# A change to a kernel

A Trainium2 kernel in raw Bass for eight cores. Each change is traced through the code before it is run; then its result is given, and at the end why.

## The inputs

From the reference program:

~~~python
kernel_name = 'mk_prb_d1_jaxref_2048_6a91f2'
def setup_inputs(seed: int = 0):
    np.random.seed(seed)
    _w = jnp.asarray
    def _L0_attn_setup():
        import jax, jax.numpy as jnp
        import numpy as np
        DIM = 2048
        N_HEADS = 32
        N_KV_HEADS = 8
        ROPE_THETA = 10000.0
        def _rope(x, theta):
            B, N, H, D = x.shape
            freq = theta ** (-(jnp.arange(D // 2, dtype=jnp.float32) * (2.0 / D)))
            phase = jnp.arange(N, dtype=jnp.float32)[:, None] * freq[None, :]
            c = jnp.cos(phase)[None, :, None, :]
            s = jnp.sin(phase)[None, :, None, :]
            x0, x1 = (x[..., 0::2], x[..., 1::2])
            return jnp.stack([x0 * c - x1 * s, x0 * s + x1 * c], axis=-1).reshape(B, N, H, D)
        key = jax.random.key(seed)
        k0, k1, k2, k3, k4 = jax.random.split(key, 5)
        B, N = (2, 1024)
        kv_dim = DIM // (N_HEADS // N_KV_HEADS)
        return {'x': jax.random.normal(k0, (B, N, DIM), jnp.float32), 'wq': jax.random.normal(k1, (DIM, DIM), jnp.float32) * 0.02, 'wk': jax.random.normal(k2, (DIM, kv_dim), jnp.float32) * 0.02, 'wv': jax.random.normal(k3, (DIM, kv_dim), jnp.float32) * 0.02, 'wo': jax.random.normal(k4, (DIM, DIM), jnp.float32) * 0.02}
    _L0_attn_in = _L0_attn_setup()
    def _L0_ffn_setup():
        import jax, jax.numpy as jnp
        import numpy as np
        EPS = 1e-05
        def _quant_weight(w):
            scale = jnp.mean(jnp.abs(w)) + EPS
            wq = jnp.clip(jnp.round(w / scale), -1.0, 1.0)
            return (wq, scale)
        def _quant_act(x):
            s = jnp.max(jnp.abs(x), axis=-1, keepdims=True) / 127.0 + EPS
            xq = jnp.clip(jnp.round(x / s), -128.0, 127.0)
            return (xq, s)
        def _qlinear(x, w):
            wq, ws = _quant_weight(w)
            xq, xs = _quant_act(x)
            y = jnp.einsum('bsi,oi->bso', xq, wq)
            return y * xs * ws
        key = jax.random.key(seed)
        k1, k2, k3, k4 = jax.random.split(key, 4)
        H, I = (2048, 8192)
        x = jax.random.normal(k1, (4, 4096, H), dtype=jnp.float32)
        w_gate = jax.random.normal(k2, (I, H), dtype=jnp.float32) * (1.0 / np.sqrt(H))
        w_up = jax.random.normal(k3, (I, H), dtype=jnp.float32) * (1.0 / np.sqrt(H))
        w_down = jax.random.normal(k4, (H, I), dtype=jnp.float32) * (1.0 / np.sqrt(I))
        return {'x': x, 'w_gate': w_gate, 'w_up': w_up, 'w_down': w_down}
    _L0_ffn_in = _L0_ffn_setup()
    _d = {
        "L0_attn_x": _L0_attn_in["x"],
        "L0_attn_wq": _L0_attn_in["wq"],
        "L0_attn_wk": _L0_attn_in["wk"],
        "L0_attn_wv": _L0_attn_in["wv"],
        "L0_attn_wo": _L0_attn_in["wo"],
        "L0_ffn_w_gate": _L0_ffn_in["w_gate"],
        "L0_ffn_w_up": _L0_ffn_in["w_up"],
        "L0_ffn_w_down": _L0_ffn_in["w_down"],
    }
    _x0 = _d["L0_attn_x"]
    _d["L0_attn_x"] = jax.random.normal(jax.random.fold_in(jax.random.key(seed), 1), (8, 2048, 2048), dtype=_x0.dtype)
    del _x0
    return _d
~~~

## The kernel

This version passes the check below. Parts that the changes do not touch are left out, as marked.

~~~python
import numpy as np
import ml_dtypes
import concourse.bass as bass
import concourse.mybir as mybir
from concourse.bass_utils import run_bass_kernel_spmd
F32 = mybir.dt.float32
BF16 = mybir.dt.bfloat16
F16 = mybir.dt.float16
F8 = mybir.dt.float8e4
AF = mybir.ActivationFunctionType
ALU = mybir.AluOpType
AXX = mybir.AxisListType.X
T = 2048
D = 2048
KV = 512
I = 8192
NH = 32
NKV = 8
NT = 16
NP = 4
NU = NT * NP
DC = 16
ICN = 64
MAGIC = float(np.float32(1.5 * 2.0 ** 23))
NEG = -1.0e30
WN = float(2048 * 8192)
_NC_CACHE = {}
def n_max(u):
    return u // NP + 1
def key_block(u, s):
    return u // NP if s == 0 else s - 1
ST0 = [sum(n_max(v) for v in range(u)) for u in range(NU + 1)]
PRE_N = [0, 0, 1, 1, 1, 1, 2, 2, 2, 2, 3, 3, 3, 3, 4, 4]
PRE0 = [sum(PRE_N[v // NP] for v in range(u)) for u in range(NU + 1)]
def pre_at(u, s):
    i = u // NP
    return sum(1 for c in range(PRE_N[i]) if (c + 1) * (i + 1) // (PRE_N[i] + 1) == s)
BLK = [(u, s) for u in range(NU) for s in range(n_max(u))]
NB = len(BLK)
def max_count(t):
    if t < 0:
        return 2
    u, s = BLK[t]
    nx = n_max(u + 1) if u + 1 < NU else 0
    return min(ST0[min(u + 3, NU)], ST0[u + 1] + -(-(s + 1) * nx // n_max(u)) + 2, NB)
def weighted_count(t):
    if t < 0:
        return 0
    u, s = BLK[t]
    return max(ST0[u] + s - 1 - (1 if s == 2 else 0), 0)
def maxima_of(t):
    return BLK[max_count(t - 1):max_count(t)]
def weighted_of(t):
    return BLK[weighted_count(t - 1):weighted_count(t)]
def last_maxima(t):
    return [v for v, s in maxima_of(t) if s == n_max(v) - 1] if t >= 0 else []
def last_weighted(t):
    return [v for v, s in weighted_of(t) if s == n_max(v) - 1] if t >= 0 else []
def side_step(u):
    return min(n_max(u) - 1, max(1, n_max(u) // 2))
def key_flip(u):
    i, p = u // NP, u % NP
    return i + 1 < NT and p == (1 if i == 0 else 2)
def ring_uses():
    n = {}
    def use(*key):
        n[key] = len(n)
    for half in range(2):
        use("xt", 0, half)
    for half in range(2):
        use("xq", 0, half)
    use("k", 0)
    use("q", 0)
    use("v", 0)
    use("q", 1)
    use("q", 2)
    use("kt", 0)
    use("qt", 0)
    use("qt", 1)
    use("qt", 2)
    for v in range(2):
        use("max", v, 0)
        use("sh", v)
    for t, (u, s) in enumerate(BLK):
        i, p = u // NP, u % NP
        for v, b in maxima_of(t):
            use("max", v, b)
        use("exp", u, s)
        if s == 0 and u + 3 < NU:
            use("q", u + 3)
        if s == side_step(u) and i + 1 < NT:
            if p == 0:
                use("xt", i + 1, 0)
                use("xt", i + 1, 1)
            elif p == 1:
                use("k", i + 1)
            elif p == 2:
                use("xq", i + 1, 0)
                use("xq", i + 1, 1)
            else:
                use("v", i + 1)
        if s == n_max(u) - 1:
            if key_flip(u):
                use("kt", i + 1)
            if u + 3 < NU:
                use("qt", u + 3)
        for v in last_maxima(t - 1):
            use("sh", v)
    return n
def rope_uses():
    r = {("k", 0): 0, ("q", 0): 1, ("q", 1): 2, ("q", 2): 3}
    for u in range(NU):
        if u + 3 < NU:
            r["q", u + 3] = len(r)
        if u % NP == 1 and u // NP + 1 < NT:
            r["k", u // NP + 1] = len(r)
    return r
RING = ring_uses()
ROPE = rope_uses()
ROPE_KEY = {r: key for key, r in ROPE.items()}
NS = 64
SWEEPS = ("a1", "b", "a6", "c5", "a7", "c3", "a4")
WFORM = {"a1": 0, "b": 2, "a6": 5, "c5": 4, "a7": 6, "c3": 1, "a4": 3}
XFORM = {"a1": 3, "b": 4, "a6": 1, "c5": 0, "a7": 2, "c3": 5, "a4": 6}
HSWEEPS = ("a1", "d4", "b", "a6", "c5", "a7", "c3")
HFORM = {"d4": 3, "a1": 0, "b": 2, "a6": 5, "c5": 4, "a7": 6, "c3": 7}
DFORM = {"d4": 1, "a1": 0, "b": 2, "a6": 5, "c5": 4, "a7": 6, "c3": 3}
def pieces():
    at = {}
    for st in range(NS):
        if st + 1 < NS:
            for k in range(4):
                at["w", st + 1, k] = len(at)
        for k in range(2):
            at["d", st, k] = len(at)
    return at
PIECE = pieces()
def build_nc():
    nc = bass.Bass("TRN2", target_bir_lowering=False)
    x_d = nc.dram_tensor("x", [T, D], F32, kind="ExternalInput")
    wq_d = nc.dram_tensor("wq", [D, D], F32, kind="ExternalInput")
    wk_d = nc.dram_tensor("wk", [D, KV], F32, kind="ExternalInput")
    wv_d = nc.dram_tensor("wv", [D, KV], F32, kind="ExternalInput")
    wo_d = nc.dram_tensor("wo", [D, D], F32, kind="ExternalInput")
    wg_d = nc.dram_tensor("wgT", [D, I], F32, kind="ExternalInput")
    wu_d = nc.dram_tensor("wuT", [D, I], F32, kind="ExternalInput")
    wd_d = nc.dram_tensor("wdT", [I, D], F32, kind="ExternalInput")
    cs_d = nc.dram_tensor("cs", [128, NT * 96], F32, kind="ExternalInput")
    mask_d = nc.dram_tensor("mask", [128, 128], BF16, kind="ExternalInput")
    pm_d = nc.dram_tensor("maskT", [128, 128], BF16, kind="ExternalInput")
    bm_d = nc.dram_tensor("maskrow", [128, 512], BF16, kind="ExternalInput")
    id_d = nc.dram_tensor("ident", [128, 128], BF16, kind="ExternalInput")
    idf_d = nc.dram_tensor("identf", [128, 128], F32, kind="ExternalInput")
    y_d = nc.dram_tensor("y", [T, D], F32, kind="ExternalOutput")
    xqT_d = nc.dram_tensor("xqT_s", [128, DC * T], F16, kind="Internal")
    aT_d = nc.dram_tensor("aT_s", [128, NT * D], BF16, kind="Internal")
    h_d = nc.dram_tensor("h_s", [128, ICN * T], F32, kind="Internal")
    wdq_d = nc.dram_tensor("wdq_s", [128, 2 * 7 * 32 * 512], F8, kind="Internal")
    parts_d = nc.dram_tensor("parts_s", [1, 256], F32, kind="Internal")
    partd_d = nc.dram_tensor("partd_s", [1, 128], F32, kind="Internal")
    sx_d = nc.dram_tensor("sx_s", [1, T], F32, kind="Internal")
    f_d = nc.dram_tensor("f_s", [1, T], F32, kind="Internal")
    A = nc.alloc_sbuf_tensor
    arena = A("arena", [128, 104192], BF16)
    def at(off, n, dt):
        ap = arena[:, off // 2:off // 2 + n * 4 // 2 if dt == F32 else off // 2 + (n if dt != F8 else n // 2)]
        return ap if dt == BF16 else ap.bitcast(dt)
    wbig = at(0, 32 * 1024, BF16)
    wpre4 = at(145408, 4 * 1024, F32)
# ... lines 170 to 206 left out
    pT = tuple(at(171008 + 2048 * k, 1024, BF16) for k in range(4))
    sh = (at(179200, 512, BF16), at(194816, 512, BF16))
    msh = (at(180224, 128, BF16), at(180480, 128, BF16))
    linv = at(180736, 512, F32)
# ... lines 211 to 245 left out
    P = nc.alloc_psum_tensor
# ... lines 247 to 250 left out
    S = nc.alloc_semaphore
    v_const, d_const, d_cs = S("v_const"), S("d_const"), S("d_cs")
    d_wk, d_wv, d_wq = S("d_wk"), S("d_wv"), [S("d_wq%d" % p) for p in range(NP)]
    full = [S("full%d" % k) for k in range(3)]
    free = [S("free%d" % k) for k in range(3)]
# ... lines 256 to 282 left out
    def pre_src(wt, k):
        return wt.ap().rearrange("(c p) o -> p c o", p=128)[:, k // 8, (k % 8) * 1024:(k % 8) * 1024 + 1024]
    def pre_down(k):
        return wd_d.ap().rearrange("(c p) o -> p c o", p=128)[:, k // 2, (k % 2) * 1024:(k % 2) * 1024 + 1024]
    def w_src(q, k):
        return (wg_d, wu_d)[q % 2].ap().rearrange("(c p) o -> p c o", p=128)[
            :, 4 * k:4 * k + 4, (q // 2) * 256:(q // 2) * 256 + 256]
    def w_out(q, k):
        half = wslot[q % 2][:, (k // 2) * 2048:(k // 2) * 2048 + 2048].rearrange("p (e c o) -> p c e o", e=2, c=8)
        return half[:, 4 * (k % 2):4 * (k % 2) + 4]
    def d_src(j, k):
        c, dp = j // 2 + 32 * k, j % 2
        return wd_d.ap()[c * 128:(c + 1) * 128, dp * 1024:dp * 1024 + 1024]
    def wf(q, f):
        return wslot[q % 2][:, f * 1024:(f + 1) * 1024]
    def df(f):
        return wdf[:, f * 512:(f + 1) * 512]
    def bank(key, half=0):
        return pair[RING[key] % 3][:, half * 512:half * 512 + 512]
    def bank16(key):
        return bank(key).bitcast(BF16)
    def both(key):
        return pair[RING[key] % 3][:]
    def wait_free(e, key):
        n = RING[key]
        if n >= 3:
            e.wait_ge(free[n % 3], n // 3)
    def wait_full(e, key):
        e.wait_ge(full[RING[key] % 3], RING[key] // 3 + 1)
    def wait_read(e, key):
        e.wait_ge(free[RING[key] % 3], RING[key] // 3 + 1)
    def filled(key):
        return full[RING[key] % 3]
    def read(key):
        return free[RING[key] % 3]
    def pe(t):
        def flip(key, src, c0, n):
            wait_free(t, key)
            for k in range(n):
                ins = t.transpose(bank16(key)[:, k * 128:(k + 1) * 128],
                                  src[:, c0 + k * 128:c0 + (k + 1) * 128], identb[:])
            ins.then_inc(filled(key))
        def x_flip(i):
            for half in range(2):
                if half == 0:
                    t.wait_ge(p_xnb, i + 1)
                flip(("xt", i, half), xnb, half * 1024, 8)
        def xq_flip(i):
            for half in range(2):
                if half == 0:
                    t.wait_ge(v_xq, i + 1)
                flip(("xq", i, half), xqb, half * 1024, 8)
        def project(key, i, w, stride, c0):
            wait_free(t, key)
            for c in range(DC):
                ins = t.matmul(bank(key), xnT[i % 2][:, c * 128:(c + 1) * 128],
                               w[:, c * stride + c0:c * stride + c0 + 512], start=c == 0, stop=c == DC - 1)
            ins.then_inc(filled(key))
        def queries(u):
            project(("q", u), u // NP, wq, 2048, (u % NP) * 512)
        def rot_flip(key, rkey):
            t.wait_ge(p_rope, ROPE[rkey] + 1)
            flip(key, qb[ROPE[rkey] % 2], 0, 4)
        def causal(key, rows):
            for eo in range(2):
                t.matmul(bank(key, eo), identb[:], rows.unsqueeze(1).broadcast_to([128, 4, 128]), start=True, stop=False)
        def max_scores(u, s):
            i, p = u // NP, u % NP
            q4 = qT[u % 4]
            key = ("max", u, s)
            wait_free(t, key)
            if s < 4 * (i // 4):
                hh, c = s % 4, s // 4
                for eo in range(2):
                    r = slice(eo * 64, eo * 64 + 64)
                    ins = t.matmul(bank(key, eo), q4[r, hh * 128:(hh + 1) * 128],
                                   kt[r, p * 2048 + c * 512:p * 2048 + (c + 1) * 512], start=True, stop=True)
            else:
                j = s
                if j == i:
                    causal(key, mkeys)
                for hh in range(4):
                    for eo in range(2):
                        r = slice(eo * 64, eo * 64 + 64)
                        ins = t.matmul(bank(key, eo)[:, hh * 128:(hh + 1) * 128], q4[r, hh * 128:(hh + 1) * 128],
                                       kt[r, p * 2048 + j * 128:p * 2048 + (j + 1) * 128], start=j < i, stop=j < i or hh == 3)
            ins.then_inc(filled(key))
        def shift_rows(u):
            key = ("sh", u)
            t.wait_ge(v_msh, u + 1)
            wait_free(t, key)
            t.matmul(bank(key), msh[u % 2], identb[:].unsqueeze(1).broadcast_to([128, 4, 128]),
                     start=True, stop=True).then_inc(filled(key))
        def scores(u, s):
            p, j = u % NP, key_block(u, s)
            key = ("exp", u, s)
            wait_free(t, key)
            if s == 0:
                causal(key, mqueries)
            for eo in range(2):
                r = slice(eo * 64, eo * 64 + 64)
                t.matmul(bank(key, eo), kt[r, p * 2048 + j * 128:p * 2048 + (j + 1) * 128], qT[u % 4][r, :],
                         start=s > 0, stop=False)
            for eo in range(2):
                r = slice(eo * 64, eo * 64 + 64)
                ins = t.matmul(bank(key, eo), ones[r, :], sh[u % 2][r, :], start=False, stop=True)
            ins.then_inc(filled(key))
        def weighted(u, s):
            p, j, n = u % NP, key_block(u, s), n_max(u)
            g = ST0[u] + s
            wait_read(t, ("exp", u, s))
            if s == 0 and u:
                t.wait_ge(v_ao, u)
            for eo in range(2):
                t.matmul(pO[eo * 64:eo * 64 + 64, :], vv[:, j * 512 + p * 128 + eo * 64:j * 512 + p * 128 + eo * 64 + 64],
                         pT[g % 4][:, eo * 512:(eo + 1) * 512], start=s == 0, stop=s == n - 1,
                         tile_position=(0, 64 * eo))
            for eo in range(2):
                ins = t.matmul(pL[eo * 64:eo * 64 + 64, :], ones[:, 0:64],
                               pT[g % 4][:, eo * 512:(eo + 1) * 512], start=s == 0, stop=s == n - 1,
                               tile_position=(0, 64 * eo))
            ins.then_inc(t_av)
# ... lines 405 to 411 left out
        project(("k", 0), 0, wk, 512, 0)
        t.wait_ge(d_wq[0], 16)
        queries(0)
        t.wait_ge(d_wv, 16)
        project(("v", 0), 0, wv, 512, 0)
        t.wait_ge(d_wq[1], 16)
        queries(1)
        t.wait_ge(d_wq[2], 16)
        queries(2)
        rot_flip(("kt", 0), ("k", 0))
        rot_flip(("qt", 0), ("q", 0))
        rot_flip(("qt", 1), ("q", 1))
        rot_flip(("qt", 2), ("q", 2))
        wait_read(t, ("kt", 0))
        for v in range(2):
            wait_read(t, ("qt", v))
            max_scores(v, 0)
            shift_rows(v)
        for st, (u, s) in enumerate(BLK):
            i, p, n = u // NP, u % NP, n_max(u)
            for v, b in maxima_of(st):
                if b == 0:
                    wait_read(t, ("qt", v))
                if b == v // NP:
                    wait_read(t, ("kt", b))
                max_scores(v, b)
            for v, b in weighted_of(st):
                if b == 0:
                    wait_read(t, ("v", v // NP))
                weighted(v, b)
            if s == 0:
                wait_read(t, ("sh", u))
            scores(u, s)
            if s == 0 and u + 3 < NU:
                if u == 0:
                    t.wait_ge(d_wq[3], 16)
                if p == 1:
                    wait_read(t, ("xt", i + 1, 0))
                    wait_read(t, ("xt", i + 1, 1))
                queries(u + 3)
            if s == side_step(u) and i + 1 < NT:
                if p == 0:
                    x_flip(i + 1)
                elif p == 1:
                    project(("k", i + 1), i + 1, wk, 512, 0)
                elif p == 2:
                    xq_flip(i + 1)
                else:
                    project(("v", i + 1), i + 1, wv, 512, 0)
            if s == n - 1:
                if key_flip(u):
                    rot_flip(("kt", i + 1), ("k", i + 1))
                if u + 3 < NU:
                    rot_flip(("qt", u + 3), ("q", u + 3))
            for v in last_maxima(st - 1):
                shift_rows(v)
        for v, b in BLK[weighted_count(NB - 1):]:
            weighted(v, b)
        t.wait_ge(v_ao, NU)
        for i in range(NT):
            sl = i % 2
            t.wait_ge(d_a[sl], 16 * (i // 2 + 1))
            for og in range(4):
                n = 4 * i + og
                if i == 0:
                    t.wait_ge(d_wo[og], 16)
                if n >= 2:
                    t.wait_ge(v_o, n - 1)
                for c in range(DC):
                    ins = t.matmul(qbank[og % 2][:], oab[sl][:, c * 128:(c + 1) * 128],
                                   wbig[:, c * 2048 + og * 512:c * 2048 + (og + 1) * 512],
                                   start=c == 0, stop=c == DC - 1)
                ins.then_inc(t_o)
            if i == 2:
                t.wait_ge(d_wrow, 16)
                t.matmul(pH[:, 0:256], onesr[:], wrow[:, 0:256], start=True, stop=True).then_inc(t_wsum)
                t.transpose(pair[2][0:16, 0:128], sx_all[:], identf[:]).then_inc(t_sxT)
        for st in range(NS):
            q = st
            A = pair[st % 2]
# ... lines 492 to 495 left out
            def sweep(name, dst, first):
                w, x = wf(q, WFORM[name]), xform[XFORM[name]]
                for c in range(8):
                    for e in range(2):
                        ins = t.matmul(dst[:, e * 512:(e + 1) * 512], w[:, c * 128:(c + 1) * 128],
                                       x[:, c * 1024 + e * 512:c * 1024 + (e + 1) * 512],
                                       start=first and c == 0, stop=c == 7, skip_group_check=True)
                ins.then_inc(t_p)
# ... lines 504 to 506 left out
            if st >= 2:
                t.wait_ge(v_gm, st // 2) if st % 2 == 0 else t.wait_ge(v_h, 4 * (st // 2))
            sweep("a1", A, True)
            t.wait_ge(v_wf, 6 * q + 2)
# ... lines 511 to 549 left out
        for r in range(8):
            g, dp = r // 2, r % 2
            banks = {"d": pair[3], "a": pair[0], "b": pair[1], "c": pair[2]}
            for k, name in enumerate(HSWEEPS):
# ... lines 554 to 569 left out
                for half in range(2):
                    n = (7 * r + k) * 2 + half
                    t.wait_ge(d_wb[n % 3], 16 * (n // 3 + 1))
                    for c in range(16):
                        cc = 16 * half + c
                        if dp == 0 and name in ("a1", "d4", "b") and cc % 2 == 0:
                            t.wait_ge(v_hs, 32 * g + (0 if name == "a1" else 16) + cc // 2 + 1)
                        if dp == 0 and name in ("a6", "c5", "a7", "c3") and cc % 8 == 0:
                            t.wait_ge(v_hf[("c5", "a6", "a7", "c3").index(name)], 4 * g + cc // 8 + 1)
# ... lines 579 to 583 left out
                    if half == 0:
                        ins.then_inc(t_wb)
                    else:
                        ins.then_inc(t_ds)
    def dve(v):
        def x_stats(i):
            v.wait_ge(d_x, 16 * (i + 1))
            for k in range(4):
                v.bn_stats(bnst[:, 6 * k:6 * k + 6], xs[:, 512 * k:512 * k + 512])
            v.drain()
            v.bn_aggr(mv[:], bnst[:])
            v.drain()
            v.tensor_scalar(var[:], mv[:, 1:2], epsv[:], None, ALU.add).then_inc(v_var)
        def x_rstd(i):
            v.wait_ge(s_rstd, i + 1)
            for _ in range(2):
                v.scalar_tensor_tensor(nwt[:, 0:1], rstd[:], var[:], rstd[:], ALU.mult, ALU.mult)
                v.drain()
                v.tensor_scalar(nwt[:, 1:2], nwt[:, 0:1], -0.5, 1.5, ALU.mult, ALU.add)
                v.drain()
                v.tensor_mul(rstd[:], rstd[:], nwt[:, 1:2])
                v.drain()
            v.tensor_scalar(negmr[:], mv[:, 0:1], rstd[:], -1.0, ALU.mult, ALU.mult).then_inc(v_negmr)
        def x_scale(i):
            v.wait_ge(s_xn, i + 1)
            v.reduce_max(xmax[:], xs, axis=AXX, apply_absolute_value=True)
            v.drain()
            v.tensor_scalar(sx_all[:, i:i + 1], xmax[:], 1.0 / 127.0, epsv[:], ALU.mult, ALU.add)
            v.drain()
            v.reciprocal(sxinv[:], sx_all[:, i:i + 1]).then_inc(v_sx)
        def x_quant(i):
            v.wait_ge(s_xr, i + 1)
            v.tensor_scalar(xqb, xs, MAGIC, None, ALU.subtract).then_inc(v_xq)
        def evict(key, dst):
            wait_full(v, key)
            v.tensor_copy(dst, bank16(key)).then_inc(read(key))
        def x_evict(i):
            for half in range(2):
                evict(("xt", i, half), xnT[i % 2][:, half * 1024:(half + 1) * 1024])
        def xq_evict(i):
            if i:
                v.wait_ge(d_xqT, 16 * i)
            for half in range(2):
                evict(("xq", i, half), xqT[:, half * 1024:(half + 1) * 1024])
        def k_evict(i):
            key = ("kt", i)
            wait_full(v, key)
            v.tensor_copy(kt.rearrange("p (g t) -> p g t", t=2048)[:, :, i * 128:(i + 1) * 128],
                          bank16(key)[:, 0:512].rearrange("p (g t) -> p g t", t=128)).then_inc(read(key))
        def q_evict(u):
            key = ("qt", u)
            wait_full(v, key)
            v.tensor_copy(qT[u % 4], bank16(key)[:, 0:512]).then_inc(read(key))
        mx4 = mx.ap().rearrange("p (e h s) -> p e h s", e=2, h=4)
        mx3 = mx.ap().rearrange("p (h s) -> p h s", h=8)
        def max_block(u, s):
            i = u // NP
            key = ("max", u, s)
            wait_full(v, key)
            if s < 4 * (i // 4):
                v.tensor_reduce(mx4[:, :, s % 4, s // 4], both(key).rearrange("p (e t) -> p e t", e=2),
                                AXX, ALU.max).then_inc(read(key))
                return
            slot = i // 4 + s - 4 * (i // 4)
            blk = both(key).rearrange("p (h t) -> p h t", h=8)
            v.tensor_reduce(mx3[:, :, slot], blk, AXX, ALU.max).then_inc(read(key))
        def shift_parts(u):
            i = u // NP
            hi, lo = (msh[u % 2].rearrange("p (e r) -> p e r", e=2)[:, :, 4 * k:4 * k + 4] for k in range(2))
            mf = mfin.ap().rearrange("p (e h) -> p e h", e=2)
            v.drain()
            v.tensor_reduce(mfin[:], mx3[:, :, 0:i // 4 + i % 4 + 1], AXX, ALU.max)
            v.drain()
            v.tensor_scalar(hi, mf, -1.0, None, ALU.mult)
            v.drain()
            v.scalar_tensor_tensor(lo, mf, -1.0, hi, ALU.mult, ALU.subtract).then_inc(v_msh)
        def shift_evict(u):
            key = ("sh", u)
            wait_full(v, key)
            v.tensor_mul(sh[u % 2], bank(key), bmask).then_inc(read(key))
        def out_scale(u):
            v.wait_ge(s_linv, u + 1)
            if u >= 2:
                v.wait_ge(d_aT[u % 2], 16 * (u // 2))
            v.tensor_mul(ao[u % 2], pO[:], linv).then_inc(v_ao)
        def absum(k):
            v.wait_ge(d_pu, 16 * (k + 1))
            v.reduce_sum(wsums[:, 128 + k:129 + k], wpu, axis=AXX, apply_absolute_value=True).then_inc(v_abs)
# ... lines 672 to 681 left out
        x_stats(0)
        x_rstd(0)
        x_scale(0)
        x_evict(0)
        x_quant(0)
        xq_evict(0)
        x_stats(1)
        x_rstd(1)
        x_scale(1)
        x_quant(1)
        k_evict(0)
        q_evict(0)
        q_evict(1)
        q_evict(2)
        for w in range(2):
            max_block(w, 0)
            shift_parts(w)
            shift_evict(w)
        for st, (u, s) in enumerate(BLK):
            i, p, n = u // NP, u % NP, n_max(u)
            for w, b in maxima_of(st):
                max_block(w, b)
                if b == n_max(w) - 1:
                    shift_parts(w)
            for w in last_weighted(st - 1):
                out_scale(w)
            if s == 0 and p == 1 and i + 2 < NT:
                x_stats(i + 2)
            if s == side_step(u) and i + 1 < NT:
                if p == 0:
                    x_evict(i + 1)
                if p == 2:
                    xq_evict(i + 1)
            for k in range(PRE0[u] + sum(pre_at(u, b) for b in range(s)), PRE0[u] + sum(pre_at(u, b) for b in range(s + 1))):
                absum(k)
            if s == n - 1:
                if p == 1 and i + 2 < NT:
                    x_rstd(i + 2)
                if p == 2 and i + 2 < NT:
                    x_scale(i + 2)
                if p == 3 and i + 2 < NT:
                    x_quant(i + 2)
                if key_flip(u):
                    k_evict(i + 1)
                if u + 3 < NU:
                    q_evict(u + 3)
            for w in last_maxima(st - 1):
                shift_evict(w)
        for w in last_weighted(NB - 1):
            out_scale(w)
        out_scale(NU - 1)
        v.wait_ge(s_abs, 128)
        v.drain()
        for w in range(2):
            v.reduce_sum(wred[:, w:w + 1], wsums[:, w * 128:(w + 1) * 128], axis=AXX)
        v.drain().then_inc(v_wred)
        def shares(q, k):
            lo = wf(q, 2 * k)
            v.wait_ge(s_g0, 2 * k + 2) if q == 0 else v.wait_ge(s_pc, PIECE["w", q, 2 * k + 1] + 1)
            two = wslot[q % 2][:, 2048 * k:2048 * k + 2048]
            v.tensor_scalar(two, two, 1.0, -1.0, ALU.min, ALU.max).then_inc(v_wf)
        def combine(q):
            v.drain()
            v.tensor_tensor(wf(q, 4), wf(q, 1), wf(q, 3), ALU.add).then_inc(v_wf)
            v.tensor_tensor(wf(q, 6), wf(q, 0), wf(q, 1), ALU.subtract)
            v.drain()
            v.tensor_tensor(wf(q, 5), wf(q, 4), wf(q, 0), ALU.subtract).then_inc(v_wf, 2)
            v.drain()
            v.tensor_tensor(wf(q, 1), wf(q, 2), wf(q, 5), ALU.subtract).then_inc(v_wf)
# ... lines 751 to 796 left out
        def hidden(n, k, b, src, order):
            v.wait_ge(s_sg, 4 * n + order)
            v.drain()
            v.tensor_tensor(gt[k], src, gt[k], ALU.mult).then_inc(v_h)
        def running_max(b):
            v.drain()
            two = rmgt[:, 2048:6144].rearrange("p (k b t) -> p b t k", k=2, b=2)[:, b]
            half = rm[:, b * 1024:(b + 1) * 1024]
            v.reduce_max(ut[1], two, axis=AXX, apply_absolute_value=True)
            v.drain()
            v.tensor_tensor(half, ut[1], half, ALU.max).then_inc(v_rm)
        def corner(st, k, b, psum, cnt, order):
            n = st // 2
            dst = gt[k] if st % 2 == 0 else ut[k]
            v.wait_ge(t_p, 7 * st + cnt)
            v.wait_ge(s_cp, 3 * st + (1, 2, 3)[k])
            if st % 2 == 0 and n:
                v.wait_ge(d_h[k], 16 * n)
            v.tensor_tensor(dst, psum[:], ut[k], ALU.add).then_inc(v_rd)
            if st % 2:
                hidden(n, k, b, ut[k], order)
                if k == 1:
                    running_max(1)
        def last_corner(st):
            n = st // 2
            A = pair[st % 2]
            v.wait_ge(t_p, 7 * st + 7)
            if st % 2 == 0:
                if n:
                    v.wait_ge(d_h[3], 16 * n)
                v.tensor_tensor(gt[3], A[:], sxb[:, 0:1024], ALU.mult).then_inc(v_gm)
            else:
                v.wait_ge(s_sg, 4 * n + 4)
                v.tensor_tensor(gt[3], A[:], gt[3], ALU.mult).then_inc(v_h)
                running_max(0)
        def down_share(j):
            v.wait_ge(s_pc, PIECE["d", j, 1] + 1)
            if j:
                v.wait_ge(d_wdq, 16 * j)
            v.tensor_scalar(wdf[:, 0:2048], wtmp, 1.0, -1.0, ALU.min, ALU.max, saturate=False).then_inc(v_wj)
            v.drain()
            v.tensor_tensor(df(4), df(1), df(0), ALU.subtract, saturate=False)
            v.tensor_tensor(df(6), df(3), df(1), ALU.subtract, saturate=False)
            v.drain()
            v.tensor_tensor(df(5), df(3), df(4), ALU.subtract, saturate=False)
            v.drain()
            v.tensor_tensor(df(1), df(2), df(5), ALU.subtract, saturate=False).then_inc(v_wd)
        for st in range(NS):
            A, B, C = pair[st % 2], pair[2], pair[3]
# ... lines 846 to 881 left out
        def h_round(g, lo, hi):
            fbg = fb[:, (g % 2) * 512:(g % 2) * 512 + 512]
            for j in range(lo, hi):
# ... lines 885 to 888 left out
                if n < 32 and n % 2 == 0:
                    v.wait_ge(d_hs[n % 5], 16 * (n // 5 + 1))
                    v.tensor_tensor(slot, slot, fbg.unsqueeze(1).broadcast_to([128, 2, 512]), ALU.mult)
                    v.drain()
                else:
                    v.wait_ge(p_hm, n // 2 + 1 if n < 32 else n - 15)
                v.tensor_scalar(raw, hst[n % 5].rearrange("p (c h t) -> p c h t", c=2, h=2), MAGIC, MAGIC,
                                ALU.add, ALU.subtract).then_inc(v_hs)
        def h_form(g, k, part):
            if g:
                v.wait_ge(t_ds, 7 * (2 * g - 1) + (5, 4, 6, 7)[k])
            v.drain()
            a, b, c, op = ((4, 1, 3, ALU.add), (5, 4, 0, ALU.subtract), (6, 0, 1, ALU.subtract),
                           (7, 2, 5, ALU.subtract))[k]
            o, x, y = (hform[f][:, part * 2048:(part + 1) * 2048] for f in (a, b, c))
            v.tensor_tensor(o, x, y, op).then_inc(v_hf[k])
        def block(r, k, psum, cnt, th, dh):
            v.wait_ge(t_ds, 7 * r + cnt)
            v.wait_ge(s_dc, 4 * r + (1, 3, 4, 2)[k])
            v.tensor_tensor(cp[k], psum[:], cp[k], ALU.add).then_inc(v_dr)
            v.drain()
            for e in range(2):
                n = 8 * r + 2 * (0, 3, 1, 2)[k] + e
                ti = 4 * (r // 2) + 2 * th + e
                v.wait_ge(d_yl[n % 4], 16 * (n // 4 + 1))
                v.scalar_tensor_tensor(yt[n % 4], cp[k][:, e * 512:(e + 1) * 512], shwd[:, ti:ti + 1], yt[n % 4],
                                       ALU.mult, ALU.add).then_inc(v_y)
# ... lines 916 to 944 left out
    def act(s):
        def x_rstd(i):
            s.wait_ge(v_var, i + 1)
            s.activation(lnv[:], var[:], AF.Ln)
            s.drain()
            s.activation(rstd[:], lnv[:], AF.Exp, scale=-0.5).then_inc(s_rstd)
        def x_norm(i):
            s.wait_ge(v_negmr, i + 1)
            s.activation(xs, xs, AF.Identity, bias=negmr[:], scale=rstd[:]).then_inc(s_xn)
        def x_round(i):
            s.wait_ge(v_sx, i + 1)
            s.wait_ge(p_xnb, i + 1)
            s.activation(xs, xs, AF.Identity, bias=magv[:], scale=sxinv[:]).then_inc(s_xr)
        def rot_evict(key, scale):
            r = ROPE[key]
            wait_full(s, key)
            if r >= 2:
                s.wait_ge(p_rope, r - 1)
            s.activation(qf[r % 2], bank(key), AF.Copy, scale=scale).then_inc(read(key))
        def v_evict(i):
            wait_full(s, ("v", i))
            s.activation(vv[:, i * 512:(i + 1) * 512], bank(("v", i)), AF.Copy).then_inc(read(("v", i)))
        def weights(u, k):
            g = ST0[u] + k
            wait_full(s, ("exp", u, k))
            if g >= 4:
                s.wait_ge(t_av, g - 3)
            s.activation(pT[g % 4], both(("exp", u, k)), AF.Exp).then_inc(read(("exp", u, k)))
        def inverse_sum(u):
            s.wait_ge(t_av, ST0[u + 1])
            if u:
                s.wait_ge(v_ao, u)
            s.activation(linv, pL[:], AF.Ln)
            s.drain()
            s.activation(linv, linv, AF.Exp, scale=-1.0).then_inc(s_linv)
        def absum(k):
            s.wait_ge(d_pg, 16 * (k + 1))
            s.activation(wpg, wpg, AF.Abs, accum_out=wsums[:, k:k + 1]).then_inc(s_abs)
        s.add_instruction(mybir.InstLoadActFuncSet(
            name=s.bass.get_next_instruction_name(), act_func_set_id=6, ins=[], outs=[]))
        s.wait_ge(v_const, 1)
        for i in range(2):
            x_rstd(i)
            x_norm(i)
            x_round(i)
        rot_evict(("k", 0), 1.0)
        rot_evict(("q", 0), 0.125)
        v_evict(0)
        rot_evict(("q", 1), 0.125)
        rot_evict(("q", 2), 0.125)
        for st, (u, b) in enumerate(BLK):
            i, p, n = u // NP, u % NP, n_max(u)
            for w in last_weighted(st):
                inverse_sum(w)
            weights(u, b)
            for k in range(PRE0[u] + sum(pre_at(u, c) for c in range(b)), PRE0[u] + sum(pre_at(u, c) for c in range(b + 1))):
                absum(k)
            if b == 0 and u + 3 < NU:
                rot_evict(("q", u + 3), 0.125)
            if b == side_step(u) and i + 1 < NT:
                if p == 1:
                    rot_evict(("k", i + 1), 1.0)
                if p == 3:
                    v_evict(i + 1)
            if b == n // 2 and i + 2 < NT:
                if p == 1:
                    x_rstd(i + 2)
                if p == 2:
                    x_norm(i + 2)
                if p == 3:
                    x_round(i + 2)
        inverse_sum(NU - 1)
        def piece(slot, out, scale, out_in):
            s.activation(slot, slot, AF.Identity, bias=magv[:], scale=scale)
            s.drain()
            return s.activation(out, out_in, AF.Identity, bias=nmagv[:])
# ... lines 1021 to 1031 left out
        def w_piece(q, k):
            r = PIECE["w", q, k]
            if q >= 2:
                s.wait_ge(t_p, 7 * (q - 1))
            s.wait_ge(d_st[r % 3], 16 * (r // 3 + 1))
            piece(stg[r % 3], w_out(q, k), wsinv[:, q % 2:q % 2 + 1],
                  stg[r % 3].rearrange("p (c e o) -> p c e o", c=4, e=2)).then_inc(s_pc)
        def d_piece(j, k):
            r = PIECE["d", j, k]
            if j:
                s.wait_ge(v_wj, j)
            else:
                s.wait_ge(v_dscl, 1)
            s.wait_ge(d_st[r % 3], 16 * (r // 3 + 1))
            piece(stg[r % 3], wtmp[:, k * 1024:(k + 1) * 1024], wsinv[:, 2:3], stg[r % 3]).then_inc(s_pc)
        def keep(st, k, psum, cnt):
            n = st // 2
            s.wait_ge(t_p, 7 * st + cnt)
            if st % 2:
                s.wait_ge(v_rd, 3 * (st - 1) + (1, 3, 2)[k])
            elif n and k == 1:
                s.wait_ge(v_rm, 2 * n)
            elif n:
                s.wait_ge(v_h, 4 * (n - 1) + (1, 3, 2)[k])
            s.activation(ut[k], psum[:], AF.Copy).then_inc(s_cp)
        def silu(n, k, order):
            s.wait_ge(v_gm, n + 1) if k == 3 else s.wait_ge(p_gm, 3 * n + order)
            s.activation(gt[k], gt[k], AF.Silu, scale=wscl[:, 0:1]).then_inc(s_sg)
        for st in range(NS):
# ... lines 1061 to 1082 left out
        def y_load(n):
            ti, col = tile_of(n)
            if n >= 4:
                s.wait_ge(d_y[n % 4], 16 * (n // 4))
            s.dma_start(yt[n % 4], y_d.ap()[ti * 128:(ti + 1) * 128, col:col + 512]).then_inc(d_yl[n % 4], 16)
        def y_store(n):
            ti, col = tile_of(n)
            s.wait_ge(v_y, n + 1)
            s.dma_start(y_d.ap()[ti * 128:(ti + 1) * 128, col:col + 512], yt[n % 4]).then_inc(d_y[n % 4], 16)
        def tile_of(n):
            r, blk, e = n // 8, n % 8 // 2, n % 2
            th, dh = ((0, 0), (1, 1), (1, 0), (0, 1))[blk]
            return 4 * (r // 2) + 2 * th + e, (r % 2) * 1024 + 512 * dh
        def hold(r, k, psum, cnt):
            s.wait_ge(t_ds, 7 * r + cnt)
            if r:
                s.wait_ge(v_y, 8 * (r - 1) + 2 * (0, 3, 1, 2)[k] + 2)
            s.activation(cp[k], psum[:], AF.Copy).then_inc(s_dc)
# ... lines 1101 to 1118 left out
    def sp(y):
        def x_load(i):
            if i:
                y.wait_ge(v_xq, i)
            y.dma_start(xs, x_d.ap()[i * 128:(i + 1) * 128, :]).then_inc(d_x, 16)
        def xq_store(i):
            wait_read(y, ("xq", i, 0))
            wait_read(y, ("xq", i, 1))
            y.dma_start(xqT_d.ap().rearrange("p (c t) -> p c t", t=T)[:, :, i * 128:(i + 1) * 128],
                        xqT.rearrange("p (c t) -> p c t", t=128)).then_inc(d_xqT, 16)
        def a_store(u):
            y.wait_ge(v_ao, u + 1)
            y.dma_start(aT_d.ap()[:, u * 512:(u + 1) * 512], ao[u % 2]).then_inc(d_aT[u % 2], 16)
        x_load(0)
        y.dma_start(identb[:], id_d.ap()).then_inc(d_const, 16)
        y.dma_start(identf[:], idf_d.ap()).then_inc(d_const, 16)
        y.dma_start(mkeys, mask_d.ap()).then_inc(d_const, 16)
        y.dma_start(mqueries, pm_d.ap()).then_inc(d_const, 16)
        y.dma_start(bmask, bm_d.ap()).then_inc(d_const, 16)
        y.dma_start(cs, cs_d.ap()).then_inc(d_cs, 16)
        x_load(1)
        xq_store(0)
        for u in range(NU):
            i, p = u // NP, u % NP
            if p == 0 and i + 2 < NT:
                x_load(i + 2)
            for k in range(PRE0[u], PRE0[u + 1]):
                if k == PRE0[u] + 1 and u:
                    a_store(u - 1)
                if k:
                    y.wait_ge(s_abs, k)
                y.dma_start(wpg, pre_src(wg_d, k)).then_inc(d_pg, 16)
                if k:
                    y.wait_ge(v_abs, k)
                y.dma_start(wpu, pre_src(wu_d, k)).then_inc(d_pu, 16)
            if u and PRE0[u + 1] - PRE0[u] < 2:
                a_store(u - 1)
            if p == 2 and i + 1 < NT:
                xq_store(i + 1)
        a_store(NU - 1)
        y.wait_ge(d_aT[0], 8 * NU)
        y.wait_ge(d_aT[1], 8 * NU)
        y.wait_ge(d_xqT, 16 * NT)
        y.wait_ge(s_abs, 128)
        y.wait_ge(v_abs, 128)
        def o_load(i):
            sl = i % 2
            if i >= 2:
                y.wait_ge(t_o, 4 * (i - 1))
            y.dma_start(oab[sl], aT_d.ap()[:, i * D:(i + 1) * D]).then_inc(d_a[sl], 16)
            if i >= 2:
                y.wait_ge(v_o, 4 * (i - 1))
            y.dma_start(xbuf[:, sl * D:(sl + 1) * D], x_d.ap()[i * 128:(i + 1) * 128, :]).then_inc(d_x2[sl], 16)
        def raw_load(k, c0, t0):
            y.dma_start(xform[3 + k].rearrange("p (c t) -> p c t", t=1024),
                        xqT_d.ap().rearrange("p (c t) -> p c t", t=T)[:, c0:c0 + 8, t0:t0 + 1024]
                        ).then_inc(d_raw[k], 16)
        o_load(0)
        for i in range(NT):
            if i + 1 < NT:
# ... lines 1179 to 1208 left out
        def stage_load(key, src):
            r = PIECE[key]
            if r >= 3:
                y.wait_ge(s_pc, r - 2)
            dst = stg[r % 3].rearrange("p (c o) -> p c o", c=4) if key[0] == "w" else stg[r % 3]
            y.dma_start(dst, src).then_inc(d_st[r % 3], 16)
        y.wait_ge(v_dred, 1)
# ... lines 1216 to 1221 left out
        for st in range(NS):
# ... lines 1223 to 1232 left out
        def factor_load(g):
            y.dma_start(fb[:, (g % 2) * 512:(g % 2) * 512 + 512],
                        f_d.ap()[:, 512 * g:512 * g + 512].broadcast_to([128, 512])).then_inc(d_fb[g % 2], 16)
        def weight_load(n):
            r, k, half = n // 14, n % 14 // 2, n % 2
            if n >= 3:
                m = n - 3
                if m % 2 == 0:
                    y.wait_ge(t_wb, m // 2 + 1)
                else:
                    y.wait_ge(t_ds, m // 2 + 1)
            off = ((r % 2) * 7 + DFORM[HSWEEPS[k]]) * 16384 + half * 8192
            y.dma_start(wdb[n % 3], wdq_d.ap()[:, off:off + 8192]).then_inc(d_wb[n % 3], 16)
# ... lines 1246 to 1254 left out
    def pool(g):
        def x_cast(i):
            g.wait_ge(s_xn, i + 1)
            if i:
                wait_full(g, ("xt", i - 1, 1))
            g.tensor_copy(xnb, xs).then_inc(p_xnb)
        def rope(key):
            r = ROPE[key]
            kind, i = key[0], key[1] // NP if key[0] == "q" else key[1]
            src, dst = qf[r % 2], qb[r % 2]
            wait_read(g, key)
            if r >= 2:
                old = ROPE_KEY[r - 2]
                wait_full(g, ("qt" if old[0] == "q" else "kt", old[1]))
            sv, rv, dv = (a.rearrange("p (h q f) -> p h q f", h=8, q=2) for a in (src, rot, dst))
            g.tensor_mul(rot.rearrange("p (h f) -> p h f", h=8), src.rearrange("p (h f) -> p h f", h=8),
# ... lines 1271 to 1280 left out
        wqs = wq_d.ap().rearrange("(c p) o -> p c o", p=128)
        for p in range(NP):
            g.dma_start(wq3[:, :, p * 512:(p + 1) * 512], wqs[:, :, p * 512:(p + 1) * 512]).then_inc(d_wq[p], 16)
            if p == 0:
# ... lines 1285 to 1292 left out
        rope(("q", 2))
        for u in range(NU):
            i, p = u // NP, u % NP
            if u + 3 < NU:
                rope(("q", u + 3))
            if p == 1 and i + 1 < NT:
# ... lines 1299 to 1305 left out
        def h_store(n, k, order):
            a, b = ((0, 0), (0, 1), (1, 1), (1, 0))[k]
            g.wait_ge(v_h, 4 * n + order)
            g.dma_start(h_d.ap().rearrange("p (c t) -> p c t", t=T)[:, 2 * n + a, b * 1024:(b + 1) * 1024],
                        gt[k]).then_inc(d_h[k], 16)
        def forms_store(j):
            c, dp = j // 2, j % 2
            g.wait_ge(v_wd, j + 1)
            g.dma_start(wdq_d.ap().rearrange("p (q f c o) -> p q f c o", q=2, f=7, c=32)[:, dp, :, c, :],
                        wdf.rearrange("p (f o) -> p f o", f=7)).then_inc(d_wdq, 16)
        def gate_scale(st, k, b, order):
            g.wait_ge(v_rd, 3 * st + order)
            g.tensor_tensor(gt[k], gt[k], sxb[:, b * 1024:(b + 1) * 1024], ALU.mult).then_inc(p_gm)
        g.wait_ge(d_sxb, 16)
        for st in range(NS):
            n = st // 2
            if st % 2 == 0:
                if n:
                    h_store(n - 1, 3, 4)
                gate_scale(st, 0, 0, 1)
            else:
                h_store(n, 0, 1)
            if st:
                forms_store(st - 1)
            if st % 2 == 0:
                gate_scale(st, 2, 1, 2)
                gate_scale(st, 1, 1, 3)
            else:
                h_store(n, 2, 2)
                h_store(n, 1, 3)
        h_store(NS // 2 - 1, 3, 4)
        forms_store(NS - 1)
        def h_load(n):
            gr, j = n // 32, n % 32
            if n >= 5:
                g.wait_ge(v_hs, n - 4)
            c0 = 2 * j
            g.dma_start(hst[n % 5].rearrange("p (c t) -> p c t", c=2),
                        h_d.ap().rearrange("p (c t) -> p c t", t=T)[:, c0:c0 + 2, 512 * gr:512 * gr + 512]
                        ).then_inc(d_hs[n % 5], 16)
# ... lines 1346 to 1370 left out
def _host_constants():
# ... lines 1372 to 1384 left out
    p64 = np.concatenate([np.arange(0, 64, 2), np.arange(1, 64, 2)])
    heads = [(2 * p + eo) * 4 + hh for p in range(NP) for hh in range(4) for eo in range(2)]
    permq = np.concatenate([h * 64 + p64 for h in heads])
    permo = np.concatenate([h * 64 + np.arange(64) for h in heads])
# ... lines 1389 to 1411 left out
~~~

## The check

Each version is built for the chip and then run in the instruction-level simulator with its race detector on. The run must end, and the outputs must be finite and agree with the reference within bounds. A version can fail by a data race, a semaphore race, a deadlock, NaN or inf, wrong values, a read of memory that it has not written, or a refusal by the build. The simulator fills memory that was never written with NaN and refuses most reads of bytes that still belong to an earlier tile.

## Change 1, to the kernel above

~~~diff
--- before.py
+++ after.py
@@ -30,11 +30,14 @@
 def key_block(u, s):
     return u // NP if s == 0 else s - 1
 ST0 = [sum(n_max(v) for v in range(u)) for u in range(NU + 1)]
-PRE_N = [0, 0, 1, 1, 1, 1, 2, 2, 2, 2, 3, 3, 3, 3, 4, 4]
+PRE_N = [0] + [2] * 13 + [3] * 2
 PRE0 = [sum(PRE_N[v // NP] for v in range(u)) for u in range(NU + 1)]
+def side_step(u):
+    return min(n_max(u) - 1, max(1, n_max(u) // 2))
 def pre_at(u, s):
-    i = u // NP
-    return sum(1 for c in range(PRE_N[i]) if (c + 1) * (i + 1) // (PRE_N[i] + 1) == s)
+    side = (0, 2, 0, 1)[u % NP]
+    n = PRE_N[u // NP]
+    return (n - min(side, n) if s == 0 else 0) + (min(side, n) if s == side_step(u) else 0)
 BLK = [(u, s) for u in range(NU) for s in range(n_max(u))]
 NB = len(BLK)
 def max_count(t):
@@ -42,7 +45,7 @@
         return 2
     u, s = BLK[t]
     nx = n_max(u + 1) if u + 1 < NU else 0
-    return min(ST0[min(u + 3, NU)], ST0[u + 1] + -(-(s + 1) * nx // n_max(u)) + 2, NB)
+    return min(ST0[min(u + 3, NU)], ST0[u + 1] + -(-(s + 1) * nx // n_max(u)) + 3, NB)
 def weighted_count(t):
     if t < 0:
         return 0
@@ -56,8 +59,8 @@
     return [v for v, s in maxima_of(t) if s == n_max(v) - 1] if t >= 0 else []
 def last_weighted(t):
     return [v for v, s in weighted_of(t) if s == n_max(v) - 1] if t >= 0 else []
-def side_step(u):
-    return min(n_max(u) - 1, max(1, n_max(u) // 2))
+def shift_of(t):
+    return [v for back in (1, 2) for v in last_maxima(t - back) if min(t - back + 2, ST0[v] - 1) == t]
 def key_flip(u):
     i, p = u // NP, u % NP
     return i + 1 < NT and p == (1 if i == 0 else 2)
@@ -83,9 +86,9 @@
         use("sh", v)
     for t, (u, s) in enumerate(BLK):
         i, p = u // NP, u % NP
+        use("exp", u, s)
         for v, b in maxima_of(t):
             use("max", v, b)
-        use("exp", u, s)
         if s == 0 and u + 3 < NU:
             use("q", u + 3)
         if s == side_step(u) and i + 1 < NT:
@@ -104,7 +107,7 @@
                 use("kt", i + 1)
             if u + 3 < NU:
                 use("qt", u + 3)
-        for v in last_maxima(t - 1):
+        for v in shift_of(t):
             use("sh", v)
     return n
 def rope_uses():
@@ -429,19 +432,19 @@
             shift_rows(v)
         for st, (u, s) in enumerate(BLK):
             i, p, n = u // NP, u % NP, n_max(u)
+            if s == 0:
+                wait_read(t, ("sh", u))
+            scores(u, s)
+            for v, b in weighted_of(st):
+                if b == 0:
+                    wait_read(t, ("v", v // NP))
+                weighted(v, b)
             for v, b in maxima_of(st):
                 if b == 0:
                     wait_read(t, ("qt", v))
                 if b == v // NP:
                     wait_read(t, ("kt", b))
                 max_scores(v, b)
-            for v, b in weighted_of(st):
-                if b == 0:
-                    wait_read(t, ("v", v // NP))
-                weighted(v, b)
-            if s == 0:
-                wait_read(t, ("sh", u))
-            scores(u, s)
             if s == 0 and u + 3 < NU:
                 if u == 0:
                     t.wait_ge(d_wq[3], 16)
@@ -463,7 +466,7 @@
                     rot_flip(("kt", i + 1), ("k", i + 1))
                 if u + 3 < NU:
                     rot_flip(("qt", u + 3), ("q", u + 3))
-            for v in last_maxima(st - 1):
+            for v in shift_of(st):
                 shift_rows(v)
         for v, b in BLK[weighted_count(NB - 1):]:
             weighted(v, b)
@@ -699,21 +702,21 @@
             shift_evict(w)
         for st, (u, s) in enumerate(BLK):
             i, p, n = u // NP, u % NP, n_max(u)
+            for w in last_weighted(st - 1):
+                out_scale(w)
             for w, b in maxima_of(st):
                 max_block(w, b)
                 if b == n_max(w) - 1:
                     shift_parts(w)
-            for w in last_weighted(st - 1):
-                out_scale(w)
             if s == 0 and p == 1 and i + 2 < NT:
                 x_stats(i + 2)
+            for k in range(PRE0[u] + sum(pre_at(u, b) for b in range(s)), PRE0[u] + sum(pre_at(u, b) for b in range(s + 1))):
+                absum(k)
             if s == side_step(u) and i + 1 < NT:
                 if p == 0:
                     x_evict(i + 1)
                 if p == 2:
                     xq_evict(i + 1)
-            for k in range(PRE0[u] + sum(pre_at(u, b) for b in range(s)), PRE0[u] + sum(pre_at(u, b) for b in range(s + 1))):
-                absum(k)
             if s == n - 1:
                 if p == 1 and i + 2 < NT:
                     x_rstd(i + 2)
@@ -725,7 +728,7 @@
                     k_evict(i + 1)
                 if u + 3 < NU:
                     q_evict(u + 3)
-            for w in last_maxima(st - 1):
+            for w in shift_of(st):
                 shift_evict(w)
         for w in last_weighted(NB - 1):
             out_scale(w)
@@ -994,9 +997,9 @@
         rot_evict(("q", 2), 0.125)
         for st, (u, b) in enumerate(BLK):
             i, p, n = u // NP, u % NP, n_max(u)
+            weights(u, b)
             for w in last_weighted(st):
                 inverse_sum(w)
-            weights(u, b)
             for k in range(PRE0[u] + sum(pre_at(u, c) for c in range(b)), PRE0[u] + sum(pre_at(u, c) for c in range(b + 1))):
                 absum(k)
             if b == 0 and u + 3 < NU:
~~~

### Trace

1. The hunks, in order.
- `PRE_N` becomes `[0] + [2]*13 + [3]*2`; `pre_at` places `absum(k)` only at s == 0 and at `side_step(u)`. Touches `wpg`, `wpu`, `d_pg`, `d_pu`, `s_abs`, `v_abs`.
- `max_count` runs one block further ahead (+3 for +2). Touches ring order and the waits on `kt`, `qt`.
- `shift_of` replaces `last_maxima(t - 1)` for the "sh" ring use, `shift_rows` and `shift_evict` (`msh`, `sh`, `v_msh`).
- `ring_uses` puts "exp" ahead of "max".
- PE issues scores, weighted, maxima instead of maxima, weighted, scores.
- DVE: `out_scale` ahead of `max_block`; `absum` ahead of `x_evict`/`xq_evict`.
- ACT: `weights` ahead of `inverse_sum`.

2. Preload totals. 4 × (13×2 + 2×3) = 128, which matches `s_abs` 128. For n_max ≥ 2, `side_step` is at least 1, so the two parts of `pre_at` add up to `PRE_N` exactly. For i = 0, where `side_step` is 0, `PRE_N` is 0. Counts are right; timing is step 7.

3. `shift_of`: does every v ≥ 2 get exactly one "sh" use before scores(v, 0)? ST0 = 0,1,2,3,4,6,8,10,12,15.
- v=2: last maximum at t=0, shift at min(2, 1) = 1. v=3: t=1, shift 2. v=4: t=2 (count min(6, 7) = 6), shift 3. v=5: t=3, shift 5. v=6: t=4 (min(10, 10)), shift 6.
- For long units the last maximum falls at s = n−4 of unit v−1, step ST0[v]−4, so the shift is at ST0[v]−2.
Each lies 1 or 2 steps after its maximum, so `back in (1, 2)` finds it, and before ST0[v]. No key is missing from `RING`.

4. `msh` and `sh` have two slots. Can `shift_parts(v+2)` overwrite `msh` before `shift_rows(v)` reads it? For v=4, the rows and `shift_evict(4)` are at step 3, and `shift_parts(6)` is at DVE step 4. `shift_evict(4)` waits `wait_full(v, key)`, filled by the reading matmul, so DVE has passed that read. For v=5 the shift is at step 5 and `shift_parts(7)` at step 6. For `sh`, the matmul of `shift_rows(4)` follows scores(2, 0) in PE order, TensorE completes matmuls in program order, and the evict waits on it. Closed by those waits.

5. ACT and weighted order. `weights` needs `t_av >= g - 3`. Scores and weighted of earlier steps precede it: at step 4, t_av ≥ 1 was met by (0,0) at step 2. `inverse_sum(0)` at step 2 waits t_av 1, issued by PE in step 2 after scores(2). `out_scale(0)` comes at DVE step 3 and `weighted(1, 0)` at PE step 3 waits `v_ao >= 1`. `out_scale` now precedes step 3's maxima on DVE, as weighted precedes them on PE. No cycle there.

6. The +3 in `max_count`. Can a diagonal maximum be scheduled before its keys are flipped? Take u=6 (i=1, p=2), n=2, steps 8 and 9.
- Step 8: min(ST0[9]=15, 10+1+3=14) = 14.
- Step 9: min(15, 10+2+3=15) = 15, so `maxima_of(9)` is BLK[14] = (8, 2).
Here b = 2 = 8 // 4, so PE runs `wait_read(t, ("kt", 2))`. The only fill of ("kt", 2) is `key_flip(6)` at s == n−1, the same step 9, later on PE: `rot_flip(("kt", i + 1), ("k", i + 1))`. With the old +2 the count at step 9 is 14 and (8, 2) waits for a later step. The awaited value RING//3 + 1 needs the read of that very use; earlier uses of its ring slot supply only RING//3. PE therefore waits for something it issues afterwards: a certain stop at step 9, if nothing stops earlier.

7. Timing of the preloads. u=4 (i=1, p=0) is the first unit with work: k = 0 and 1. `side = (0, 2, 0, 1)[0]` = 0, so `pre_at(4, 0)` = 2. At step 4, the s=0 step, DVE runs `absum(0)` and `absum(1)`; the second has `v.wait_ge(d_pu, 32)`.

SP at u=4: it loads k=0 into `wpg` and `wpu`. At k=1, `if k == PRE0[u] + 1 and u: a_store(u - 1)` comes first, and `a_store(3)` is `y.wait_ge(v_ao, 4)`. Only after it are the k=1 loads issued.

When does `v_ao` reach 4? That is `out_scale(3)`. `weighted_count` at (4,0) is 4+0−1 = 3, and at (4,1) it is 4, so (3,0) is weighted at step 5 and `out_scale(3)` is at DVE step 6. DVE is still at step 4 in `absum(1)`. Even `out_scale(2)` is at step 5.

So DVE waits for d_pu = 32, SP's load of k=1 waits for v_ao = 4, and v_ao = 4 waits for DVE beyond that wait. ACT stands in the same place: its `absum(1)` at step 4 waits `d_pg` 32, so `inverse_sum(3)` is not reached either. A closed cycle.

Did the old placement avoid it? At u=24 (i=6, two pieces) the first came at s = 7 // 3 = 2 and the second at 14 // 3 = 4, while `out_scale(u-1)` runs at s = 2. So yes; the cycle is new.

8. Could an earlier fault be met in steps 0 to 4? The ring tables and all three consumers use the same new order: exp, max, q, side use, flips, sh. At step 0: exp(0,0), max(2,0), q(3), xt(1,0) and (1,1), qt(3). At step 3: exp(3,0), max(5,0) and (5,1), then q(6), v(1), qt(6), sh(4). Fills and reads on each engine follow that order. `wait_free` keeps one bank pair of the ring to one use at a time, so no PSUM bank conflict shows there. The kt(1) flip at the end of step 1 precedes max(4,1) at step 2. Rope is partly left out, but its waits printed here are untouched.

9. Weighing. The first fault met is the cycle of step 7 at t=4: DVE's `absum(1)`, SP's `a_store(3)` and DVE's later `out_scale(3)`, on every schedule. Another is PE's wait on kt(2) at t=9, also certain. Nothing traced before t=4 races or reads unwritten bytes. The forecast is a run that does not end.

Verdict before the run: it deadlocks (chance of passing: 2 in 100).

### Result

The version deadlocked.

~~~text
DeadlockException: Deadlock detected!
simulate(): machine quiescent with 5 timeline(s) still parked — deadlock:
  Core 0: SP waits for DVE, DVE waits for SP.
  Core 0: SP is stuck at I-37214 (EventSemaphore, just before kernel.py:1134): v_ao (Sem129) is 2 and must be >= 3. DVE I-24902 (TensorTensor, kernel.py:671) would add 1, but comes 6 instructions after I-24896, where DVE is stuck; 61 more instructions would add to it.
  Core 0: DVE is stuck at I-24896 (EventSemaphore, just before kernel.py:674): d_pu (Sem133) is 0 and must be >= 16. SP I-37219 (DMACopy, kernel.py:1156) would add 16, but comes 5 instructions after I-37214, where SP is stuck; 127 more instructions would add to it.
  Core 0: ACT is stuck at I-31431 (EventSemaphore, just before kernel.py:985): d_pg (Sem132) is 0 and must be >= 16. SP I-37218 (DMACopy, kernel.py:1153) would add 16, but comes 4 instructions after I-37214, where SP is stuck; 127 more instructions would add to it.
  Core 0: PL is stuck at I-39366 (EventSemaphore, just before kernel.py:1273): free0 (Sem112) is 16 and must be >= 17. ACT I-31437 (Activation, kernel.py:966) would add 1, but comes 6 instructions after I-31431, where ACT is stuck; 447 more instructions would add to it.
  Core 0: PE is stuck at I-588 (EventSemaphore, just before kernel.py:400): v_ao (Sem129) is 2 and must be >= 3. DVE I-24902 (TensorTensor, kernel.py:671) would add 1, but comes 6 instructions after I-24896, where DVE is stuck; 61 more instructions would add to it.
~~~

## Trying a fix

Step 7 has the right engines, one piece late. SP stands in `a_store(2)`, issued at u=3: v_ao is 2, needs 3. `pre_at` now puts `absum(0)` at step 4, (4, 0), where DVE wants d_pu 16 and ACT d_pg 16; both k=0 loads follow that store. (2, 0) is weighted at step 4, so `out_scale(2)` is DVE's step 5. PE awaits v_ao 3 too; Pool awaits free0 17 from ACT. `a_store(3)` between the loads of u=4 would close it again, and later units with p = 0 or p = 2 likewise. SP must issue a unit's loads before `a_store(u - 1)`, and u=4's before `a_store(2)` as well; moving stores keeps the new placement. Step 6's kt(2) wait needs count 14 at step 9: the lead stays 2 where `n_max(u)` is 2.

~~~diff
--- before.py
+++ after.py
@@ -46,5 +46,6 @@
     u, s = BLK[t]
     nx = n_max(u + 1) if u + 1 < NU else 0
-    return min(ST0[min(u + 3, NU)], ST0[u + 1] + -(-(s + 1) * nx // n_max(u)) + 3, NB)
+    lead = 2 if n_max(u) == 2 else 3
+    return min(ST0[min(u + 3, NU)], ST0[u + 1] + -(-(s + 1) * nx // n_max(u)) + lead, NB)
 def weighted_count(t):
     if t < 0:
@@ -1147,6 +1148,4 @@
                 x_load(i + 2)
             for k in range(PRE0[u], PRE0[u + 1]):
-                if k == PRE0[u] + 1 and u:
-                    a_store(u - 1)
                 if k:
                     y.wait_ge(s_abs, k)
@@ -1155,5 +1154,7 @@
                     y.wait_ge(v_abs, k)
                 y.dma_start(wpu, pre_src(wu_d, k)).then_inc(d_pu, 16)
-            if u and PRE0[u + 1] - PRE0[u] < 2:
+            if u == NP:
+                a_store(u - 2)
+            if u and u != NP - 1:
                 a_store(u - 1)
             if p == 2 and i + 1 < NT:
~~~

Loads of u=4 now wait only for `absum`. Loads of u=6 follow `a_store(4)`, whose `out_scale(4)` heads DVE step (6, 0), before its `absum`. `ao` slots hold: `out_scale(4)` needs store 2, issued in iteration 4. With lead 2, (8, 2) moves to step 10, after the kt(2) flip; its shift falls at 11, before scores at 12. The remaining risk is the left-out placement of `wpg` and `wpu`, filled earlier than before. Passing is likely. Chance of passing: 80 in 100.

The patched version passed the check.

The run confirms the patched version in the simulator; it was not run on a chip. The patch cures the cycle. It gives up the earlier stores and, in units 4 to 7, the extra lead. "Loads of u=4 now wait only for `absum`" is false: `x_load(3)` and `a_store(1)` wait first. "SP must issue a unit's loads before" is too broad: u=13 needs no such move. The lead of 2 was not tested alone. `wpg`'s placement is left out.

## Why change 1 failed

Each engine's stream is in order, so a load behind a waiting store cannot start, and a consumer that waits for that load cannot reach its own later increment. This rule decides the case.

**Before the change.** The first `absum` stood at s=1 of u=8, step 13. `a_store(6)` needs `out_scale(6)`, which DVE ran at step 12.

A chip would hang too (not run): the Trainium skill's page on debugging hangs lists unsatisfiable semaphore waits as a cause.

The trace in hindsight. The outcome was right and the mechanism real, but the pair named was one piece late.

Step 7 decided it.
- False in step 7: "DVE is still at step 4 in `absum(1)`"; it is in `absum(0)`. "its `absum(1)` at step 4 waits `d_pg` 32" is `absum(0)` against 16.
- False in step 7: "it loads k=0 into `wpg` and `wpu`"; SP stops at u=3, so neither load is issued, and the waits on `d_pu` = 32 and `v_ao` = 4 are not reached.
- Step 8 missed `a_store(2)` at u=3.
- False in step 9: "`absum(1)`, SP's `a_store(3)`" as first met; it is `absum(0)` and `a_store(2)`.

Step 6 recounts correctly: `max_count(9)` is 15, so (8, 2) needs `kt` 2 before its flip. No run reached it. The patched version lacks that fault.

Steps 2 to 5 recount correctly.

To carry over. When work fed by loads moves earlier on a consumer, list every wait that the issuing engine must pass before each of those loads, those of earlier loop trips included, and check that none of them depends, directly or through other engines, on an instruction that the consumer runs only after its own wait for that load.
